# A change to a kernel

A Trainium2 kernel in raw Bass. Each change is traced through the code before it is run; then its result is given, and at the end why.

## The inputs

From the reference program:

~~~python
kernel_name = 'mk_perceiver_d4_seqx_r8_a6d029'
~~~

The reference program's inputs, by name, type and shape:

~~~text
x: float32 [32, 32, 128]
ctx_1024: float32 [32, 257, 128]
fside_Bx16xSxS2_0: float32 [32, 16, 32, 257]
mask_BxS2_bk1: bool [32, 257]
L0_xattn_Wk: float32 [128, 128]
L0_xattn_Wv: float32 [128, 128]
L0_xattn_bv: float32 [128]
L0_xattn_Wq: float32 [128, 128]
L0_xattn_bq: float32 [128]
L0_xattn_Wo: float32 [128, 128]
L0_xattn_bo: float32 [128]
L0_attn_Wq: float32 [128, 128]
L0_attn_Wk: float32 [128, 128]
L0_attn_Wv: float32 [128, 128]
L0_attn_Wg: float32 [128, 128]
L0_attn_Wo: float32 [128, 128]
L0_attn_gamma: float32 [128]
L0_attn_beta: float32 [128]
L0_ffn_Wg: float32 [128, 8]
L0_ffn_Ws1: float32 [128, 256]
L0_ffn_Ws3: float32 [128, 256]
L0_ffn_Ws2: float32 [256, 128]
L0_ffn_We1: float32 [8, 128, 256]
L0_ffn_We3: float32 [8, 128, 256]
L0_ffn_We2: float32 [8, 256, 128]
L1_xattn_Wq: float32 [128, 1024]
L1_xattn_Wkv: float32 [128, 2048]
L1_xattn_Wo: float32 [1024, 128]
L1_xattn_bo: float32 [128]
L1_attn_wq: float32 [128, 128]
L1_attn_wk: float32 [32, 128]
L1_attn_wv: float32 [32, 128]
L1_attn_wo: float32 [128, 128]
L1_ffn_gate_w: float32 [128, 4]
L1_ffn_gate_b: float32 [4]
L1_ffn_dp_w1: float32 [128, 64]
L1_ffn_dp_b1: float32 [64]
L1_ffn_dp_w2: float32 [64, 1]
L1_ffn_dp_b2: float32 [1]
L1_ffn_ew1: float32 [4, 128, 256]
L1_ffn_eb1: float32 [4, 256]
L1_ffn_ew2: float32 [4, 256, 128]
L1_ffn_eb2: float32 [4, 128]
L2_xattn_Wq: float32 [128, 128]
L2_xattn_Wk: float32 [128, 128]
L2_xattn_Wv: float32 [128, 128]
L2_xattn_Wo: float32 [128, 128]
L2_xattn_W1: float32 [512, 128]
L2_xattn_b1: float32 [512]
L2_xattn_W2: float32 [128, 512]
L2_xattn_b2: float32 [128]
L2_xattn_g1: float32 [128]
L2_xattn_be1: float32 [128]
L2_xattn_g2: float32 [128]
L2_xattn_be2: float32 [128]
L2_attn_Wq: float32 [128, 128]
L2_attn_bq: float32 [128]
L2_attn_Wk: float32 [128, 128]
L2_attn_bk: float32 [128]
L2_attn_Wv: float32 [128, 128]
L2_attn_bv: float32 [128]
L2_attn_Wo: float32 [128, 128]
L2_attn_bo: float32 [128]
L2_attn_rel_bias: float32 [32, 16]
L2_attn_W1: float32 [128, 128]
L2_attn_b1: float32 [128]
L2_attn_W2: float32 [128, 128]
L2_attn_b2: float32 [128]
L2_ffn_Wg: float32 [4, 128, 4]
L2_ffn_bg: float32 [4, 4]
L2_ffn_W1: float32 [4, 128, 512]
L2_ffn_b1: float32 [4, 512]
L2_ffn_W2: float32 [4, 512, 128]
L2_ffn_b2: float32 [4, 128]
L3_xattn_Wq: float32 [128, 128]
L3_xattn_bq: float32 [128]
L3_xattn_Wk: float32 [128, 128]
L3_xattn_bk: float32 [128]
L3_xattn_Wv: float32 [128, 128]
L3_xattn_bv: float32 [128]
L3_xattn_Wo: float32 [128, 128]
L3_xattn_bo: float32 [128]
L3_attn_W_qkv: float32 [384, 128]
L3_attn_W_proj: float32 [128, 128]
L3_attn_b_proj: float32 [128]
L3_attn_ln_gamma: float32 [128]
L3_attn_ln_beta: float32 [128]
L3_attn_spatial_centers: float32 [128, 2]
L3_ffn_U1: float32 [128, 32]
L3_ffn_V1: float32 [32, 512]
L3_ffn_b1: float32 [512]
L3_ffn_U2: float32 [512, 32]
L3_ffn_V2: float32 [32, 128]
L3_ffn_b2: float32 [128]
~~~

## The kernel

This version passes the check below. Parts that the changes do not touch are left out, as marked.

~~~python
from contextlib import ExitStack
import concourse.bass as bass
from concourse import mybir
F32 = mybir.dt.float32
I32 = mybir.dt.int32
ALU = mybir.AluOpType
ACT = mybir.ActivationFunctionType
AX = mybir.AxisListType.X
P = 128
B = 32
S = 32
NT = B * S // P
TOK = B * S
KEYS = 257
# ... lines 15 to 17 left out
DK = 8
FQ = P + 1
DH1 = 64
UNIT = 256
# ... lines 22 to 41 left out
    at, spans = 0, {}
# ... lines 43 to 50 left out
ROWS = ["l0x_bo", "l0a_gamma", "l0a_beta", "l1x_bo", "l1f_b2_0", "l1f_b2_1", "l1f_b2_2", "l1f_b2_3",
# ... lines 52 to 54 left out
SMALL_L1GATE, SMALL_DPB2, SMALL_L2GATE = 0, 4, 8
# ... lines 56 to 66 left out
    def up(self, name, k=1):
        self.n[name] = self.n.get(name, 0) + k
        return self.value(name)
# ... lines 70 to 83 left out
def perceiver(nc, ctxT, ctxN, fside, mask, wpack, wrows, l1x_w, units, relb, x_in, out):
    ctx = ExitStack()
    with ctx:
# ... lines 87 to 92 left out
        XNT = sb("XNT", [P, TOK])
# ... lines 94 to 97 left out
        ACC = sb("ACC", [P, NT, P])
        ACCB = sb("ACCB", [P, NT, P])
        CTX = sb("CTX", [P, 2, 2592])
        WB = sb("WB", [P, 2, WCOLS])
# ... lines 102 to 104 left out
        SM = sb("SM", [P, 1456])
# ... lines 106 to 109 left out
        PS = ctx.enter_context(nc.psum_tensor("PS", [P, 8, 512], F32))
        PSF = PS[:, :, :].rearrange("p b n -> p (b n)")
        def w(name):
            a, n = SPANS[name]
            return W[:, a:a + n]
        def row(name):
            return RB[:, ROWS.index(name), :]
# ... lines 117 to 120 left out
        def col(name, n=1):
            a = SPANS["cols"][0] + COLS[name]
            return W[:, a:a + n]
# ... lines 124 to 152 left out
        sig = {n: ctx.enter_context(nc.semaphore(n)) for n in names}
# ... lines 154 to 221 left out
        c_select = ACCB[:, 4:8, :].rearrange("p t n -> p (t n)")
# ... lines 223 to 228 left out
        second = SM[:, 728:736]
# ... lines 230 to 249 left out
        g_l = SM[:, 200:264]
# ... lines 251 to 256 left out
        g_h = ar(5120, TOK)
        g_z = SM[:, 408:480].rearrange("p (j t) -> p j t", j=9)
# ... lines 259 to 263 left out
        def _(sp):
# ... lines 265 to 314 left out
            def l1_load(b, k, free):
# ... lines 316 to 322 left out
                src = ctxN[bass.ds(b, 1), 2 * P:KEYS, :].rearrange("j p f -> (j p) f").broadcast_to([P, FQ])
# ... lines 324 to 331 left out
            load_units("l1f")
# ... lines 333 to 388 left out
        def _(pe):
# ... lines 390 to 401 left out
            def keep_clock(k, times, cols=512):
                for _ in range(times):
                    pe.matmul(PS[:, k, 0:cols], ident, W[:, 0:cols], start=True, stop=True, skip_group_check=True)
# ... lines 405 to 407 left out
            def x_written(hh, k):
                pe.wait_ge(sig[("x_half_a", "x_half_d")[hh]], k)
# ... lines 410 to 427 left out
            def ff(layer, src, gates=None, second=False, close=True):
                gated = LAYERS_FF[layer][0]
                u0, nu = FF_UNITS[layer]
                def up(q, hh, first=False):
                    if hh == 0:
                        pe.wait_ge(sig[f"unit_landed{q}"], seen.up(f"unit_landed{q}", 16))
                    for c in range(2):
                        if not first:
                            pe.wait_ge(sig["h_ready"], seen.up("h_ready"))
                        m = pe.matmul(bank(2 * c), WB[:, q, 128 * c:128 * c + 128],
                                      src[:, 512 * hh:512 * hh + 512], start=True, stop=True)
                        if gated:
                            m = pe.matmul(bank(2 * c + 1), WB[:, q, UNIT + 128 * c:UNIT + 128 * c + 128],
                                          src[:, 512 * hh:512 * hh + 512], start=True, stop=True)
                        m.then_inc(sig["up_ready"], 1)
# ... lines 443 to 452 left out
                if not second:
                    half_taken(0)
                if gated and not second:
                    half_taken(1)
                up(0, 0, first=True)
                if not gated and not second:
                    half_taken(1)
                if gates:
                    gates()
# ... lines 462 to 494 left out
            keep_clock(2, 3, 256)
# ... lines 496 to 588 left out
            keep_clock(2, 2)
            pe.wait_ge(sig["w_l0"], 16)
            turn(XN)
            for t in range(NT):
                if t % 4 == 0:
                    half_taken(t // 4)
                if t in (2, 3):
                    x_written(t - 2, 1)
# ... lines 597 to 600 left out
            keep_clock(4, 3)
# ... lines 602 to 626 left out
            keep_clock(2, 2)
            turn(XN)
            x_written(0, 2)
# ... lines 630 to 634 left out
            m.then_inc(sig["gate_mm"], 1)
            ff("l0f", XNT, lambda: keep_clock(5, 5), second=True)
            keep_clock(2, 2)
# ... lines 638 to 739 left out
            def c_hide(half, groups):
                for g in groups:
                    r = slice(32 * g, 32 * g + 32)
                    for b in range(4):
                        pe.matmul(c_out_at(half, b, g).rearrange("p (m k) -> p m k", k=32), ident[r, r],
                                  w("causal")[r].unsqueeze(1).broadcast_to([32, 16, 32]), start=True, stop=False,
# ... lines 746 to 790 left out
            def c_spread(half):
                pe.wait_ge(sig["c_rec_taken"], seen.up("c_rec_taken"))
                if half == 0:
                    pe.wait_ge(sig["c_select"], seen.up("c_select"))
                for tt in range(4):
                    m = pe.matmul(PS[:, 4 * half + 1, P * tt:P * tt + P], c_select[0:64, P * tt:P * tt + P],
# ... lines 797 to 808 left out
            def self_attention(q, k, v, o, wrote, causal, bias=None):
# ... lines 810 to 813 left out
                first, second = (0, 1), (2, 3)
# ... lines 815 to 834 left out
                hide(0, second)
                c_scores(0, second, query, causal)
# ... lines 837 to 839 left out
                keep_clock(4, 1)
                keep_clock(5, 1)
# ... lines 842 to 844 left out
                x_written(0, wrote)
                x_written(1, wrote)
                hide(1, second)
                c_scores(1, second, query, causal)
# ... lines 849 to 857 left out
                if bias:
                    pe.wait_ge(sig["bias_ready"], bias)
# ... lines 860 to 870 left out
                keep_clock(2, 1)
# ... lines 872 to 935 left out
            taken("c_select")
            self_attention("l1a_q", "l1a_k", 0, "l1a_o", 3, True)
            turn(XN)
            x_written(0, 4)
            for t in range(NT):
                if t % 4 == 0:
# ... lines 942 to 959 stand in the diff
                def x_keys(k, first=False):
                    pe.wait_ge(sig[f"ctx_landed{k}"], seen.up(f"ctx_landed{k}", 32 if biased else 16))
                    if not first:
                        pe.wait_ge(sig["xv_taken"], seen.up("xv_taken"))
# ... lines 964 to 1027 left out
                if biased:
                    pe.wait_ge(sig["rows_landed"], 32)
                    for k, name in enumerate(("l2x_g1", "l2x_be1")):
                        pe.transpose(PS[:, 7, P + P * k:2 * P + P * k], row(name), ident)
# ... lines 1032 to 1072 left out
                if bias:
                    pe.wait_ge(sig["bias_ready"], bias)
# ... lines 1075 to 1081 left out
            keep_clock(2, 1)
            turn(Z)
            ff("l2x", ZT)
            keep_clock(2, 9)
# ... lines 1086 to 1113 left out
            keep_clock(4, 6)
            seen.up("norm_act", 4)
            seen.up("norm_ready", 4)
            def moe_round(r):
                turn(XN) if r == 0 else turn(ACC, "down_used")
                src = XNT if r == 0 else ZT
                def gates():
# ... lines 1121 to 1123 left out
                    m.then_inc(sig["gate_mm"], 1)
                ff("l2f", src, gates, close=r == 3)
            for r in range(4):
                moe_round(r)
            keep_clock(2, 2)
# ... lines 1129 to 1133 left out
            keep_clock(2, 1)
# ... lines 1135 to 1164 left out
            x_written(0, 6)
            x_written(1, 6)
# ... lines 1167 to 1192 left out
        def _(act):
            seen = Tally(act)
            def f(o, i, fn=ACT.Identity, **k):
                return act.activation(o, i, fn, **k)
            def prepare(fn):
                f(SM[:, 592:593], ident[:, 0:1], fn).then_inc(sig["act_ran"], 1)
                act.wait_ge(sig["act_ran"], seen.up("act_ran"))
            def norm(src, dst, eps=eps_col):
                prepare(ACT.Sqrt)
                def root(hh):
                    act.wait_ge(sig["var_ready"], seen.up("var_ready"))
                    f(SD[:, 0, 4 * hh:4 * hh + 4], MV[:, 4 * hh:4 * hh + 4, 1], ACT.Sqrt, bias=eps)\
                        .then_inc(sig["std_ready"], 1)
                    act.wait_ge(sig["std_ready"], seen.up("std_ready"))
                def tile(t):
                    f(dst[:, t, :], src(t), bias=SD[:, 2, t:t + 1], scale=SD[:, 1, t:t + 1])\
# ... lines 1209 to 1217 left out
            def turned(dst, then=None, carried=False, **affine):
                act.wait_ge(sig["turned"], seen.up("turned"))
                seen.up("turned")
                f(dst[:, 0:512], PS[:, 0, :], **affine).then_inc(sig["turned_a"], 1)
                act.wait_ge(sig["turned_a"], seen.up("turned_a"))
                if carried:
                    act.copy(flat(X)[:, 0:512], PS[:, 6, :]).then_inc(sig["x_half_a"], 1)
# ... lines 1225 to 1231 stand in the diff
                    if gated:
                        for c in range(2):
                            act.wait_ge(sig["up_ready"], seen.up("up_ready"))
                            if not landed:
                                act.wait_ge(sig["h_ready"], seen.up("h_ready"))
                            f(f_s[c], PS[:, 2 * c, :], fn).then_inc(sig["act_half"], 1)
                            act.wait_ge(sig["act_half"], seen.up("act_half"))
                        return
                    for c in range(2):
                        act.wait_ge(sig["up_ready"], seen.up("up_ready"))
                        if c == 0 and not landed:
                            act.wait_ge(sig["down_ready"], seen.up("down_ready"))
                        f(f_h[hh][:, c, :], PS[:, 2 * c, :], fn,
# ... lines 1245 to 1250 stand in the diff
                trips = (nu - 2) // 2
                if trips > 0:
                    def body(i):
                        for q in (1, 0):
                            for hh in range(2):
                                half(q, hh)
                    per = {"up_ready": 8, "act_half": 8, "h_ready": 8} if gated else \
                        {"up_ready": 8, "h_ready": 8, "down_ready": 4}
                    seen.loop(trips, per, body)
                half(1, 0)
                half(1, 1)
                if nu % 2:
                    half(0, 0)
                    half(0, 1)
                if gated:
                    seen.up("h_ready", 2)
                    seen.up("down_ready", 2 * nu)
                else:
                    seen.up("down_ready", 2)
# ... lines 1270 to 1278 left out
            prepare(ACT.Exp)
            act.wait_ge(sig["lin_ready"], seen.up("lin_ready"))
            f(l0_qt[:, 0:512], PS[:, 2, :], bias=col("l0x_bq")).then_inc(sig["lin_taken"], 1)
# ... lines 1282 to 1285 left out
            f(l0_qp[:, 0:512], PS[:, 4, :], scale=float(P) ** -0.5).then_inc(sig["lin_taken"], 1)
            act.wait_ge(sig["lin_taken"], seen.up("lin_taken"))
            def l0_exp(s):
# ... lines 1289 to 1291 left out
                f(l0_p[s % 4], PS[:, s % 2, 0:KEYS], ACT.Exp, bias=l0_neg[s % 4], accum_out=l0_sum[s % 4])\
# ... lines 1293 to 1318 left out
            turned(XNT[:, :], ACT.Exp, True)
            le = ar(2048, 2048).rearrange("p (t n) -> p t n", t=NT)
            lvg = ar(4096, 2048).rearrange("p (c t n) -> p t c n", c=2, t=NT)
            for hh in range(2):
# ... lines 1323 to 1325 left out
                f(le[:, t4, :], PS[:, b4, 0:256], ACT.Exp).then_inc(sig["act_ran"], 1)
# ... lines 1327 to 1332 left out
            def weight_products(m_out):
                dst, scale = ((y_A, float(DH1) ** -0.5), (y_M, 1.0))[m_out]
                for k in range(4):
                    act.wait_ge(sig["y_w_ready"], seen.up("y_w_ready"))
                    f(dst[:, 4 * k:4 * k + 4, :], PS[:, 2 + k, :].rearrange("p (h n) -> p h n", h=4),
                      scale=scale).then_inc(sig["y_w_taken"], 1)
# ... lines 1339 to 1345 left out
            act.wait_ge(sig["gate_mm"], seen.up("gate_mm"))
            f(g_e, PS[:, 6, 0:64], ACT.Sigmoid).then_inc(sig["gate_act"], 1)
            act.wait_ge(sig["gate_act"], seen.up("gate_act"))
            ff("l0f")
            norm(tile_of(X), XN)
            turned(XNT[:, :], ACT.Exp)
# ... lines 1352 to 1359 left out
            def y_exp(k, first):
# ... lines 1361 to 1364 left out
                f(y_P[q], y_C, ACT.Exp).then_inc(sig["yexp"], 1)
# ... lines 1366 to 1370 left out
            def y_last_exp(first):
# ... lines 1372 to 1374 left out
                f(y_pl, y_lc, ACT.Exp).then_inc(sig["yl_exp"], 1)
# ... lines 1376 to 1410 left out
            def c_keys(bank, at, batches, heads):
                dst = c_kb[:, P * at:P * (at + batches)].rearrange("p (n h k) -> p h n k", n=batches, h=4)
                of = PS[:, bank, 0:32 * batches].rearrange("p (n k) -> p n k", n=batches)
                for h in heads:
                    name = "ck_taken" if h == 3 else "act_ran"
                    f(dst[:, h], of, scale=w("mask4")[:, h:h + 1]).then_inc(sig[name], 1)
                    act.wait_ge(sig[name], seen.up(name))
            def c_exp(u):
                act.wait_ge(sig["c_shift"], seen.up("c_shift"))
                f(c_p[u], c_p[u], ACT.Exp).then_inc(sig["c_exp"], 1)
# ... lines 1421 to 1433 left out
            def self_attention(scale, second_norm=False):
                norm(carried_tile, XN)
                turned(XNT[:, :])
                if second_norm:
                    act.wait_ge(sig["second_var"], 1)
                    f(second, second, ACT.Sqrt, bias=eps_col).then_inc(sig["second_std"], 1)
                    act.wait_ge(sig["second_std"], 1)
                prepare(ACT.Exp)
                act.wait_ge(sig["ck_ready"], seen.up("ck_ready"))
                c_keys(0, 0, 8, range(4))
                for half in range(2):
# ... lines 1445 to 1449 left out
                    f(c_q[:, 512 * half:512 * half + 512], PS[:, 4, :], scale=scale).then_inc(sig["cq_taken"], 1)
# ... lines 1451 to 1471 left out
                c_turned(6, 2)
                c_turned(7, 3)
                c_sums(1)
                c_weighed(1)
# ... lines 1476 to 1494 stand in the diff
                    .then_inc(sig["kv_taken_a"], 1)
            def cross(bk):
                def x_keys(k):
                    act.wait_ge(sig["xk_ready"], seen.up("xk_ready"))
                    f(x_k[k % 2], PS[:, 0, 0:KEYS], bias=col(bk) if bk else 0.0).then_inc(sig["xk_taken"], 1)
# ... lines 1500 to 1508 left out
                def x_exp(q, g):
                    if g < 2:
                        act.wait_ge(sig["xmax"], seen.up("xmax"))
                    src, scale = (PS[:, x_bank(g), 0:KEYS], 1.0) if bk else (x_s[q][:, g, :], -1.0)
                    f(x_p[q][:, g, :], src, ACT.Exp, bias=x_neg[q][:, g:g + 1], scale=scale,
# ... lines 1514 to 1543 left out
            turned(XNT[:, :], ACT.Exp)
            cross(None)
            norm(carried_tile, Z)
            turned(ZT[:, :], LAYERS_FF["l2x"][1], scale=z_scale, bias=z_shift)
            ff("l2x")
            norm(tile_of(ACC), Z)
            norm(tile_of(X), XN)
            turned(XNT[:, :], ACT.Exp)
            act.wait_ge(sig["lin_ready"], seen.up("lin_ready"))
            for k in (0, 2):
                if k:
                    act.wait_ge(sig["lin_ready"], seen.up("lin_ready", 2))
                f(staged(k), PSF[:, TOK + TOK * k:2 * TOK + TOK * k].rearrange("p (u x) -> p u x", u=H),
                  bias=col("l2a_b" + "qkv"[k])).then_inc(sig["pair_staged"], 1)
# ... lines 1558 to 1567 left out
            for h in (0, 1):
                name = "ck_taken" if h else "act_ran"
                f(dst[:, h], of, scale=w("mask4")[:, h:h + 1]).then_inc(sig[name], 1)
# ... lines 1571 to 1591 left out
            f(OT[:, 0:512], PS[:, 2, :], bias=col("l2a_b1")).then_inc(sig["lin_taken"], 1)
# ... lines 1593 to 1595 left out
            def gate_exp():
                act.wait_ge(sig["gate_shift"], seen.up("gate_shift"))
                f(g_e[:, 0:32], g_e[:, 0:32], ACT.Exp).then_inc(sig["gate_act"], 1)
                act.wait_ge(sig["gate_act"], seen.up("gate_act"))
                prepare(LAYERS_FF["l2f"][1])
            for r in range(4):
                turned(XNT[:, :] if r == 0 else ZT[:, :], LAYERS_FF["l2f"][1])
                ff("l2f", gate_exp)
            norm(tile_of(X), XN)
            turned(XNT[:, :], ACT.Exp)
# ... lines 1606 to 1613 left out
            for hh in range(2):
                for c in range(4):
                    act.wait_ge(sig["up_ready"], seen.up("up_ready"))
                    f(r_h[hh][c], PS[:, r_up[hh][c], :], LAYERS_FF["l3f"][1],
                      bias=WB[:, c // 2, 3 * UNIT + c % 2:3 * UNIT + c % 2 + 1]).then_inc(sig["h_ready"], 1)
# ... lines 1619 to 1626 left out
        def _(dve):
            seen = Tally(dve)
            def tt(o, a, b, op):
                return dve.tensor_tensor(o, a, b, op)
# ... lines 1631 to 1679 left out
            def rank_gates(E, low):
                pairs = NT * E * E
                v = lambda a: a[:, 0:pairs].rearrange("p (t e j) -> p t e j", t=NT, e=E)
                gl = g_l[:, 0:NT * E].rearrange("p (t e) -> p t e", t=NT)
                other = gl.unsqueeze(2).broadcast_to([P, NT, E, E])
                own = gl.unsqueeze(3).broadcast_to([P, NT, E, E])
                lw = low.rearrange("p (e j) -> p e j", e=E).unsqueeze(1).broadcast_to([P, NT, E, E])
                tt(v(g_a), other, own, ALU.is_equal).then_inc(sig["dve_ran"], 1)
                dve.wait_ge(sig["dve_ran"], seen.up("dve_ran"))
                tt(v(g_a), v(g_a), lw, ALU.mult).then_inc(sig["dve_ran"], 1)
                dve.wait_ge(sig["dve_ran"], seen.up("dve_ran"))
                tt(v(g_b), other, own, ALU.is_gt).then_inc(sig["dve_ran"], 1)
                dve.wait_ge(sig["dve_ran"], seen.up("dve_ran"))
                tt(v(g_a), v(g_a), v(g_b), ALU.add).then_inc(sig["dve_ran"], 1)
                dve.wait_ge(sig["dve_ran"], seen.up("dve_ran"))
                rk = g_rank[:, 0:NT * E]
                dve.tensor_reduce(rk, g_a[:, 0:pairs].rearrange("p (m j) -> p m j", j=E), AX, ALU.add)\
                    .then_inc(sig["dve_ran"], 1)
                dve.wait_ge(sig["dve_ran"], seen.up("dve_ran"))
            def share(E, weights):
# ... lines 1700 to 1703 left out
                dve.tensor_reduce(g_m, rk, AX, ALU.add).then_inc(sig["dve_ran"], 1)
# ... lines 1705 to 1707 left out
                tt(f_w[:, :, 0:E], rk, g_m.unsqueeze(2).broadcast_to([P, NT, E]), ALU.mult)\
                    .then_inc(sig["expert_weights"], 1)
                dve.wait_ge(sig["expert_weights"], seen.up("expert_weights"))
            def softmax_gates():
                gl = g_l[:, 0:32].rearrange("p (t e) -> p t e", t=NT)
                ge = g_e[:, 0:32].rearrange("p (t e) -> p t e", t=NT)
                dve.tensor_reduce(g_m, gl, AX, ALU.max).then_inc(sig["dve_ran"], 1)
                dve.wait_ge(sig["dve_ran"], seen.up("dve_ran"))
                tt(ge, gl, g_m.unsqueeze(2).broadcast_to([P, NT, 4]), ALU.subtract).then_inc(sig["gate_shift"], 1)
                dve.wait_ge(sig["gate_shift"], seen.up("gate_shift"))
            def ff(layer, into=ACC, middle=None):
                gated, _, weighed = LAYERS_FF[layer]
                u0, nu = FF_UNITS[layer]
# ... lines 1721 to 1760 left out
                else:
                    per = {"down_ready": 4, "down_used": 4, "dve_ran": 12}
                    if layer == "l2f":
# ... lines 1764 to 1772 left out
                    elif layer == "l1f":
# ... lines 1774 to 1779 left out
                    elif layer == "l2x":
# ... lines 1781 to 1791 left out
            dve.memset(SM[:, 500:501], 1.0).then_inc(sig["dve_ran"], 1)
# ... lines 1793 to 1806 left out
            for s in range(L0_TURNED):
                dve.tensor_copy(l0_cT[s][:, :, 2 * P:KEYS], c_lastT[:, 4 * s:4 * s + 4].unsqueeze(2))\
# ... lines 1809 to 1813 left out
            dve.tensor_scalar(l0_qt[:, 512:1024], PS[:, 3, :], col("l0x_bq"), None, ALU.add)\
# ... lines 1815 to 1834 left out
            def l0_value_bias(hh):
                dve.wait_ge(sig["lin_ready"], 4 + hh + 1)
                dve.tensor_scalar(l0_ct[:, 512 * hh:512 * hh + 512], PS[:, 7 - 6 * hh, :], col("l0x_bv"), None, ALU.add)\
# ... lines 1838 to 1872 left out
                dve.tensor_scalar(lq[:, t4, :], PS[:, b4, 0:256], 0.0, None, ALU.max).then_inc(sig["dve_ran"], 1)
# ... lines 1874 to 1883 left out
            r1, r2 = SM[:, 600:728], SM[:, 728:856]
            dve.tensor_reduce(r1, qk.rearrange("p (m d) -> p m d", d=DK), AX, ALU.add).then_inc(sig["dve_ran"], 1)
            dve.wait_ge(sig["dve_ran"], seen.up("dve_ran"))
            dve.wait_ge(sig["l0a_ksum"], seen.up("l0a_ksum"))
            tt(v3(qs), PSF[:, 0:1024].rearrange("p (t n) -> p t n", t=NT), lq[:, :, 0:128], ALU.mult)\
                .then_inc(sig["dve_ran"], 1)
            dve.wait_ge(sig["dve_ran"], seen.up("dve_ran"))
            dve.tensor_reduce(r2, qs.rearrange("p (m d) -> p m d", d=DK), AX, ALU.add).then_inc(sig["dve_ran"], 1)
            dve.wait_ge(sig["dve_ran"], seen.up("dve_ran"))
            dve.tensor_scalar(r2, r2, 1e-6, None, ALU.add).then_inc(sig["dve_ran"], 1)
# ... lines 1894 to 1898 left out
            tt(lv.rearrange("p (m d) -> p m d", d=DK), lv.rearrange("p (m d) -> p m d", d=DK),
                   r1.unsqueeze(2).broadcast_to([P, 128, DK]), ALU.mult).then_inc(sig["dve_ran"], 1)
# ... lines 1901 to 1914 left out
            seen.up("gate_mm")
            dve.wait_ge(sig["gate_act"], seen.up("gate_act"))
            dve.tensor_copy(g_l, g_e).then_inc(sig["dve_ran"], 1)
            dve.wait_ge(sig["dve_ran"], seen.up("dve_ran"))
            rank_gates(8, w("rank_low8"))
            dve.tensor_scalar(g_rank, g_rank, 2.0, None, ALU.is_lt).then_inc(sig["dve_ran"], 1)
            dve.wait_ge(sig["dve_ran"], seen.up("dve_ran"))
            share(8, g_e)
            dve.tensor_scalar(f_w[:, :, 0:8], f_w[:, :, 0:8], 1.0 / 3.0, None, ALU.mult).then_inc(sig["dve_ran"], 1)
# ... lines 1924 to 1927 left out
            ff("l0f", into=X)
# ... lines 1929 to 1931 left out
            dve.tensor_scalar(y_hi, MK[:, :, :], 10.0, -5.0, ALU.mult, ALU.add).then_inc(sig["dve_ran"], 1)
# ... lines 1933 to 1953 left out
            def y_norm(k, first):
# ... lines 1955 to 1964 left out
                tt(y_U, t[:, :, 0:P], y_r.unsqueeze(2).broadcast_to([P, HG, P]), ALU.mult).then_inc(sig["yu_taken"], 1)
# ... lines 1966 to 1988 left out
            def c_shift(u):
                dve.wait_ge(sig["c_scores"], seen.up("c_scores"))
                src = PSF[:, 512 * u:512 * u + 512].rearrange("p (m k) -> p m k", k=32)
                dve.tensor_reduce(c_max[u], src, AX, ALU.max).then_inc(sig["dve_ran"], 1)
                dve.wait_ge(sig["dve_ran"], seen.up("dve_ran"))
                tt(c_p[u].rearrange("p (m k) -> p m k", k=32), src, c_max[u].unsqueeze(2).broadcast_to([P, 16, 32]),
# ... lines 1995 to 2044 left out
                c_close(1, pairs)
            layernorm(carried_tile, XN, True)
            turned(XNT[:, :])
# ... lines 2048 to 2057 stand in the diff
            dve.tensor_scalar(z(1), z(0), -1.0, None, ALU.mult).then_inc(sig["dve_ran"], 1)
            dve.wait_ge(sig["dve_ran"], seen.up("dve_ran"))
            tt(z(1), z(0), z(1), ALU.max).then_inc(sig["gate_entropy"], 1)
# ... lines 2061 to 2067 stand in the diff
            dve.wait_ge(sig["dve_ran"], seen.up("dve_ran"))
            dve.tensor_scalar(z(0), z(0), 0.0, 1.0, ALU.max, ALU.min).then_inc(sig["dve_ran"], 1)
            dve.wait_ge(sig["dve_ran"], seen.up("dve_ran"))
            dve.tensor_scalar(z(0), z(0), 3.0, 1.0, ALU.mult, ALU.add).then_inc(sig["dve_ran"], 1)
            dve.wait_ge(sig["dve_ran"], seen.up("dve_ran"))
            dve.tensor_scalar(z(1), z(0), 1.5, 1.0, ALU.is_ge, ALU.add).then_inc(sig["dve_ran"], 1)
            dve.wait_ge(sig["dve_ran"], seen.up("dve_ran"))
            dve.tensor_scalar(z(4), z(0), 2.5, None, ALU.is_gt).then_inc(sig["dve_ran"], 1)
            dve.wait_ge(sig["dve_ran"], seen.up("dve_ran"))
            tt(z(1), z(1), z(4), ALU.add).then_inc(sig["dve_ran"], 1)
            dve.wait_ge(sig["dve_ran"], seen.up("dve_ran"))
            dve.tensor_scalar(z(4), z(0), 3.5, None, ALU.is_ge).then_inc(sig["dve_ran"], 1)
# ... lines 2080 to 2095 stand in the diff
            def take_queries(bq):
                dve.wait_ge(sig["xq_mm"], seen.up("xq_mm"))
                scale = float(DK) ** -0.5
                if bq:
                    ins = dve.tensor_scalar(x_q, PSF[:, 1024:2048], col(bq), scale, ALU.add, ALU.mult)
                else:
                    ins = dve.tensor_scalar(x_q, PSF[:, 1024:2048], scale, None, ALU.mult)
                ins.then_inc(sig["xq_ready"], 1)
                dve.wait_ge(sig["xq_ready"], seen.up("xq_ready"))
            def cross(biased, bv):
                dve.wait_ge(sig["last_ready"], seen.up("last_ready"))
                if biased:
                    dve.tensor_copy(z_scale, PS[:, 7, P:P + 1]).then_inc(sig["dve_ran"], 1)
                    dve.tensor_copy(z_shift, PS[:, 7, 2 * P:2 * P + 1]).then_inc(sig["dve_ran"], 1)
# ... lines 2110 to 2112 left out
                def x_max(k, pair):
                    q = k % 2
                    dve.wait_ge(sig["xs_ready"], seen.up("xs_ready"))
                    if biased:
                        if pair == 0:
                            dve.wait_ge(sig[f"ctx_landed{k}"], seen.up(f"ctx_landed{k}", 32))
                        dve.memset(SM[:, 502:503], 0.0)
                        for g in (pair, pair + 2):
                            ins = dve.tensor_tensor_reduce(
                                out=x_s[q][:, g, :], in0=PS[:, x_bank(g), 0:KEYS], in1=c_F[k][:, g, :], scale=-1.0,
# ... lines 2123 to 2142 left out
                def x_tail(b, q, first=False):
# ... lines 2144 to 2146 left out
                    m4 = w("mask4").unsqueeze(2).broadcast_to([P, 4, 32])
# ... lines 2148 to 2192 left out
                if bv:
                    dve.tensor_scalar(OT[:, :], OT[:, :], col(bv), None, ALU.add).then_inc(sig["x_out"], 1)
# ... lines 2195 to 2204 left out
            tt(flat(ACC), PSF[:, 3072:4096], flat_rows("l2x_b2"), ALU.add).then_inc(sig["acc_ready"], 1)
            dve.wait_ge(sig["acc_ready"], seen.up("acc_ready"))
            ff("l2x")
# ... lines 2208 to 2224 left out
            dve.tensor_scalar(staged(1), PSF[:, 2048:3072].rearrange("p (u x) -> p u x", u=H), col("l2a_bk"), None,
                              ALU.add).then_inc(sig["pair_staged_d"], 1)
            dve.wait_ge(sig["pair_staged_d"], 1)
            def kv_take(b, n, k, values=True):
                dve.wait_ge(sig["kv_ready"], 2 * n + 1)
                dve.tensor_scalar(kv_k(b), PS[:, k, 0:KEYS], col("l3x_bk"), None, ALU.add).then_inc(sig["kv_taken"], 1)
# ... lines 2231 to 2239 left out
            dve.tensor_copy(c_q[:, 0:512].rearrange("p (m c) -> p m c", c=H), pair_part(0)[:, 0:32, :])                .then_inc(sig["dve_ran"], 1)
# ... lines 2241 to 2256 left out
            dve.tensor_scalar(OT[:, 512:1024], PS[:, 3, :], col("l2a_b1"), None, ALU.add)\
# ... lines 2258 to 2273 left out
            dve.tensor_copy(flat(ACC), flat(XN)).then_inc(sig["dve_ran"], 1)
            dve.wait_ge(sig["dve_ran"], seen.up("dve_ran"))
            for r in range(4):
                if r:
                    turned(ZT[:, :])
                dve.wait_ge(sig["gate_mm"], seen.up("gate_mm"))
                gb = small[:, SMALL_L2GATE + 4 * r:SMALL_L2GATE + 4 * r + 4].unsqueeze(1).broadcast_to([P, NT, 4])
                tt(g_l[:, 0:32].rearrange("p (t e) -> p t e", t=NT),
                       PS[:, 6, 0:32].rearrange("p (t e) -> p t e", t=NT), gb, ALU.add).then_inc(sig["dve_ran"], 1)
                dve.wait_ge(sig["dve_ran"], seen.up("dve_ran"))
                softmax_gates()
                rank_gates(4, w("rank_low4"))
                dve.tensor_scalar(g_rank[:, 0:32], g_rank[:, 0:32], 2.0, None, ALU.is_lt).then_inc(sig["dve_ran"], 1)
                dve.wait_ge(sig["dve_ran"], seen.up("dve_ran"))
                dve.wait_ge(sig["gate_act"], seen.up("gate_act"))
# ... lines 2289 to 2292 left out
                ff("l2f", into, middle=lambda: expert_biases(into))
# ... lines 2294 to 2299 left out
            tt(second, MV[:, :, 1], SD[:, 1, :], ALU.mult).then_inc(sig["dve_ran"], 1)
            dve.wait_ge(sig["dve_ran"], seen.up("dve_ran"))
            tt(second, second, SD[:, 1, :], ALU.mult).then_inc(sig["second_var"], 1)
            dve.wait_ge(sig["second_var"], 1)
            turned(XNT[:, :])
            def second_root():
                dve.wait_ge(sig["second_std"], 1)
                dve.reciprocal(second, second).then_inc(sig["second_root"], 1)
# ... lines 2308 to 2326 left out
        def _(pool):
            seen = Tally(pool)
            pool.wait_ge(sig["l0_rows_landed1"], 16)
            pool.dma_start(RB[:, 0:1, :], wrows[:, 0:1, :].rearrange("a r n -> (a) r n").broadcast_to([P, 1, P]))\
                .then_inc(sig["rows_landed"], 16)
            for j in range(4):
                src = ctxN[:, 2 * P:KEYS, 0:P].rearrange("(s j) o f -> j (o s) f", j=4)[j:j + 1]
                pool.dma_start(l0_last[32 * j:32 * j + 32], src.broadcast_to([32, L0X_STEPS, P]))\
                    .then_inc(sig["relb_landed"], 16)
            def bias(name):
# ... lines 2337 to 2343 left out
            bias("l0x_bo")
            pool.wait_ge(sig["l0_rows_landed0"], 32)
            pool.wait_ge(sig["relb_landed"], 64)
            for g in ("l0", "l1", "l2", "l3"):
                a, cols = SPANS["group_" + g]
                if g == "l1":
                    pool.dma_start(RB[:, 1:, :], wrows[:, 1:, :].rearrange("a r n -> (a) r n")
                                   .broadcast_to([P, len(ROWS) - 1, P])).then_inc(sig["rows_landed"], 16)
                    pool.dma_start(MK[:, 0:2, :], mask[0:2 * P, :].rearrange("(c p) b -> p c b", c=2))\
                        .then_inc(sig["mask_landed"], 16)
                    pool.dma_start(MK[:, 2, :], mask[2 * P:KEYS, :].broadcast_to([P, B]))\
                        .then_inc(sig["mask_landed"], 16)
                pool.dma_start(W[:, a:a + cols], wpack[:, a:a + cols]).then_inc(sig["w_" + g], 16)
            for j in range(4):
                pool.dma_start(r_raw[32 * j:32 * j + 32], relb.broadcast_to([32, 512])).then_inc(sig["relb_landed"], 16)
# ... lines 2359 to 2367 left out
            seen.up("expert_weights")
            def pair_bias_table():
                pool.wait_ge(sig["relb_landed"], 128)
                pool.wait_ge(sig["w_l2"], 16)
                for j in range(4):
                    r = slice(32 * j, 32 * j + 32)
                    pool.tensor_copy(r_by_bucket[r], r_raw[r].rearrange("p (k m j) -> p j m k", k=32, m=4)[:, j])\
                        .then_inc(sig["pool_ran"], 1)
                    seen.up("pool_ran")
                pool.wait_ge(sig["pool_ran"], seen.up("pool_ran", 0))
                hot = w("onehot").rearrange("p (k u) -> p k u", k=32)
                for m in range(4):
                    pool.tensor_tensor(r_rows, hot, r_by_bucket[:, m].unsqueeze(1).broadcast_to([P, 32, 32]), ALU.mult)\
                        .then_inc(sig["pool_ran"], 1)
                    pool.wait_ge(sig["pool_ran"], seen.up("pool_ran"))
                    for half in (16, 8, 4, 2, 1):
                        o = r_rows[:, :, 0:half] if half > 1 else r_small.unsqueeze(2)
                        pool.tensor_tensor(o, r_rows[:, :, 0:half], r_rows[:, :, half:2 * half], ALU.add)\
                            .then_inc(sig["pool_ran"], 1)
                        pool.wait_ge(sig["pool_ran"], seen.up("pool_ran"))
                    pool.tensor_copy(r_table[:, P * m:P * m + P].rearrange("p (h k) -> p h k", h=4),
                                     r_small.unsqueeze(1).broadcast_to([P, 4, 32])).then_inc(sig["pool_ran"], 1)
                    pool.wait_ge(sig["pool_ran"], seen.up("pool_ran"))
# ... lines 2391 to 2393 left out
            pool.tensor_copy(VW[:, 3, :].rearrange("p (c r) -> p c r", c=4),
                             w("l3f_u1")[:, 0:32].unsqueeze(1).broadcast_to([P, 4, 32])).then_inc(sig["pool_ran"], 1)
            seen.up("pool_ran")
            for k, of in enumerate((w("l1a_v"), w("l3a_v"), ident)):
                pool.tensor_copy(VW[:, k, :].rearrange("p (h g d) -> p h g d", h=4, g=HG),
# ... lines 2399 to 2404 stand in the diff
                if k == 0:
                    pool.wait_ge(sig["yl_exp"], seen.up("yl_exp"))
                if not (first and k < 2):
                    pool.wait_ge(sig["yu_taken"], seen.up("yu_taken"))
                pool.wait_ge(sig[f"ctx_landed{k}"], seen.up(f"ctx_landed{k}", 48))
                pool.tensor_tensor(y_T[k % 2], y_last[k].unsqueeze(1).broadcast_to([P, HG, FQ]),
                                   y_pl[:, :, k].unsqueeze(2).broadcast_to([P, HG, FQ]), ALU.mult)\
# ... lines 2412 to 2418 left out
            def spread_values():
                for tt in range(4):
                    pool.tensor_copy(c_select[0:64, P * tt:P * tt + P].rearrange("p (g h d) -> p g h d", g=HG, h=4),
                                     ident[0:64, 0:64].rearrange("p (g t h) -> p g t h", g=HG, t=4)[:, :, tt]
                                     .unsqueeze(3).broadcast_to([64, HG, 4, DK]))                        .then_inc(sig["c_select" if tt == 3 else "pool_ran"], 1)
                    seen.up("c_select" if tt == 3 else "pool_ran")
                each = w("head_mask")[:, 0:32].rearrange("p (h d) -> p h d", h=4).unsqueeze(1).broadcast_to([P, 64, 4, DK])
                for half in range(2):
                    pool.wait_ge(sig["cv_taken"], seen.up("cv_taken"))
                    of = c_vc[:, 512 * half:512 * half + 512].rearrange("p (m d) -> p m d", d=DK)
                    pool.tensor_tensor(c_vb[:, 2048 * half:2048 * half + 2048].rearrange("p (m h d) -> p m h d", h=4, d=DK),
                                       of.unsqueeze(2).broadcast_to([P, 64, 4, DK]), each, ALU.mult)\
                        .then_inc(sig["c_vb_ready"], 1)
# ... lines 2432 to 2438 stand in the diff
                    we = f_w[:, :, e:e + 1].broadcast_to([P, NT, P])
                    dst = ACCB if e == 0 else Z
                    pool.tensor_tensor(dst[:, :, :], rows_t(name), we, ALU.mult).then_inc(sig["pool_ran"], 1)
                    pool.wait_ge(sig["pool_ran"], seen.up("pool_ran"))
                    if e:
                        ins = pool.tensor_tensor(ACCB[:, :, :], ACCB[:, :, :], Z[:, :, :], ALU.add)
                        name = "bias_ready" if e == 3 else "pool_ran"
# ... lines 2446 to 2449 left out
            def spread(extra):
                pool.wait_ge(sig["xq_ready"], seen.up("xq_ready"))
                m16 = w("mask16").unsqueeze(2).broadcast_to([P, H, 32])
                def x_queries(b, q, first):
                    if not first:
                        pool.wait_ge(sig["xs_ready"], seen.up("xs_ready", 2))
                    qv = x_q[:, bass.ds(b * 32, 32)].unsqueeze(1).broadcast_to([P, H, 32])
# ... lines 2457 to 2459 left out
                fold = w("fold").unsqueeze(1).broadcast_to([P, HG, 32])
                def x_sums(q, a):
# ... lines 2462 to 2464 left out
                    pool.tensor_tensor(x_m[q][:, :, a, :], fold, by.unsqueeze(2).broadcast_to([P, HG, 32]),
                                       ALU.mult).then_inc(sig["xsum_spread"], 1)
                    seen.up("xsum_spread")
                def x_tail(b, q, spread=None):
                    pool.wait_ge(sig["xt_ready"], seen.up("xt_ready", 3))
                    pool.tensor_tensor(x_u[:, 0:2, :], x_t[q][:, 0:2, :], x_t[q][:, 2:4, :], ALU.add)\
                        .then_inc(sig["pool_ran"], 1)
                    seen.up("pool_ran")
                    if spread is not None:
                        x_sums(spread, 0)
                    pool.wait_ge(sig["pool_ran"], seen.up("pool_ran", 0))
                    pool.tensor_tensor(x_u[:, 2, :], x_u[:, 0, :], x_u[:, 1, :], ALU.add).then_inc(sig["pool_ran"], 1)
                    seen.up("pool_ran")
                    if spread is not None:
                        x_sums(spread, 1)
                    pool.wait_ge(sig["pool_ran"], seen.up("pool_ran", 0))
# ... lines 2481 to 2493 left out
                seen.loop(B // 2 - 2, {"xexp": 2 * HG, "xs_ready": 4, "xsum_spread": 4, "xqb": 2, "xt_ready": 6,
                                       "pool_ran": 4, "x_out": 2},
# ... lines 2496 to 2503 left out
            bias("l2x_be2")
# ... lines 2505 to 2518 left out
            for h in range(4):
                pool.tensor_scalar(keys[:, :, h], of, w("mask4")[:, h:h + 1], None, ALU.mult)\
                    .then_inc(sig["ck_taken_p" if h == 3 else "pool_ran"], 1)
                if h < 3:
                    seen.up("pool_ran")
# ... lines 2524 to 2536 left out
            bias("l3x_bo")
            spread(True)
            normed(16)
            pool.tensor_tensor(x_shift, row("l3a_lnb"), row("l3a_bp"), ALU.add).then_inc(sig["pool_ran"], 1)
            seen.up("pool_ran")
            pool.wait_ge(sig["second_root"], 1)
            pool.tensor_tensor(Z[:, :, :], XN[:, :, :], second.unsqueeze(2).broadcast_to([P, NT, P]), ALU.mult)\
                .then_inc(sig["pool_ran"], 1)
            pool.wait_ge(sig["pool_ran"], seen.up("pool_ran"))
            pool.tensor_tensor(Z[:, :, :], Z[:, :, :], rows_t("l3a_lng"), ALU.mult).then_inc(sig["pool_ran"], 1)
            pool.wait_ge(sig["pool_ran"], seen.up("pool_ran"))
            pool.tensor_tensor(Z[:, :, :], Z[:, :, :], x_shift.unsqueeze(1).broadcast_to([P, NT, P]), ALU.add)\
                .then_inc(sig["pool_ran"], 1)
            pool.wait_ge(sig["pool_ran"], seen.up("pool_ran"))
# ... lines 2551 to 2557 left out
            bias("l3f_b2")
    return nc
def kernel(**inputs):
# ... lines 2561 to 2568 left out
        at, n = SPANS[name]
# ... lines 2570 to 2581 left out
    for E in (8, 4):
        e = np.arange(E)
        put(f"rank_low{E}", np.broadcast_to((e[None, :] < e[:, None]).astype(f).reshape(1, -1), (P, E * E)))
# ... lines 2585 to 2594 left out
    put("l1f_dp1", a["L1_ffn_dp_w1"])
    put("l1f_dp2", a["L1_ffn_dp_w2"])
# ... lines 2597 to 2615 left out
        at = SPANS["cols"][0] + COLS[name]
# ... lines 2617 to 2624 left out
    put_col("l1f_dpb1", a["L1_ffn_dp_b1"][:, None])
# ... lines 2626 to 2638 left out
    small = rows[0, ROWS.index("small")]
    small[SMALL_L1GATE:SMALL_L1GATE + 4] = a["L1_ffn_gate_b"]
    small[SMALL_DPB2:SMALL_DPB2 + 1] = a["L1_ffn_dp_b2"]
    small[SMALL_L2GATE:SMALL_L2GATE + 16] = a["L2_ffn_bg"].reshape(-1)
# ... lines 2643 to 2660 left out
    for e in range(4):
        unit(FF_UNITS["l1f"][0] + e, a["L1_ffn_ew1"][e], None, a["L1_ffn_eb1"][e], a["L1_ffn_ew2"][e])
# ... lines 2663 to 2704 left out
~~~

## The check

Each version is built for the chip and then run in the instruction-level simulator with its race detector on. The run must end, and the outputs must be finite and agree with the reference within bounds. A version can fail by a data race, a semaphore race, a deadlock, NaN or inf, wrong values, a read of memory that it has not written, or a refusal by the build. The simulator fills memory that was never written with NaN and refuses most reads of bytes that still belong to an earlier tile.

## Change 1, to the kernel above

~~~diff
--- before.py
+++ after.py
@@ -942,18 +942,19 @@
                     half_taken(t // 4)
                 m = pe.matmul(PS[:, 6, 4 * t:4 * t + 4], XNT[:, P * t:P * t + P], w("l1f_gate"),
                               start=True, stop=True)
+            m.then_inc(sig["gate_mm"], 1)
             for hh in range(2):
-                m = pe.matmul(PS[0:64, 2 + hh, :], w("l1f_dp1"), XNT[:, 512 * hh:512 * hh + 512],
+                m = pe.matmul(PS[0:64, 4 + hh, :], w("l1f_dp1"), XNT[:, 512 * hh:512 * hh + 512],
                               start=True, stop=True)
             m.then_inc(sig["gate_mm"], 1)
-            keep_clock(4, 1)
-            pe.wait_ge(sig["gate_hidden"], seen.up("gate_hidden"))
-            x_written(1, 4)
-            for t in range(NT):
-                m = pe.matmul(PS[:, 7, t:t + 1], g_h[0:64, P * t:P * t + P], w("l1f_dp2")[0:64, :],
-                              start=True, stop=True)
-            m.then_inc(sig["gate_mm"], 1)
-            ff("l1f", XNT, lambda: keep_clock(5, 3), second=True)
+            def entropy():
+                pe.wait_ge(sig["gate_hidden"], seen.up("gate_hidden"))
+                x_written(1, 4)
+                for t in range(NT):
+                    m = pe.matmul(PS[:, 7, t:t + 1], g_h[0:64, P * t:P * t + P], w("l1f_dp2")[0:64, :],
+                                  start=True, stop=True)
+                m.then_inc(sig["gate_mm"], 1)
+            ff("l1f", XNT, entropy, second=True)
             keep_clock(2, 2)
             def cross(kname, vname, biased, src, bias=None):
                 sel = w("head_mask")[:, 0:32]
@@ -1225,7 +1226,7 @@
                     act.wait_ge(sig["x_half_a"], seen.up("x_half_a"))
                 if then:
                     prepare(then)
-            def ff(layer, gates=None):
+            def ff(layer, gates=None, between=None):
                 gated, fn, _ = LAYERS_FF[layer]
                 nu = FF_UNITS[layer][1]
                 def half(q, hh, landed=False):
@@ -1245,6 +1246,8 @@
                                  bias=WB[:, q, 3 * UNIT + c:3 * UNIT + c + 1]).then_inc(sig["h_ready"], 1)
                         act.wait_ge(sig["h_ready"], seen.up("h_ready"))
                 half(0, 0, True)
+                if between:
+                    between()
                 half(0, 1, not gated)
                 if gates:
                     gates()
@@ -1476,19 +1479,20 @@
             self_attention(float(DK) ** -0.5)
             norm(carried_tile, XN)
             turned(XNT[:, :], ACT.Exp, True)
-            act.wait_ge(sig["gate_mm"], seen.up("gate_mm"))
-            f(g_h[0:64, :], PSF[0:64, 1024:2048], ACT.Relu, bias=col("l1f_dpb1")[0:64, :])\
+            act.wait_ge(sig["gate_mm"], seen.up("gate_mm", 2))
+            f(g_h[0:64, :], PSF[0:64, 2048:3072], ACT.Relu, bias=col("l1f_dpb1")[0:64, :])\
                 .then_inc(sig["gate_hidden"], 1)
             act.wait_ge(sig["gate_hidden"], seen.up("gate_hidden"))
-            act.wait_ge(sig["gate_entropy"], seen.up("gate_entropy"))
-            f(g_z[:, 2, :], g_z[:, 1, :], ACT.Exp, scale=-1.0).then_inc(sig["gate_act"], 1)
-            act.wait_ge(sig["gate_act"], seen.up("gate_act"))
-            f(g_z[:, 3, :], g_z[:, 2, :], ACT.Ln, bias=SM[:, 500:501]).then_inc(sig["gate_act"], 1)
-            act.wait_ge(sig["gate_act"], seen.up("gate_act"))
             act.wait_ge(sig["gate_shift"], seen.up("gate_shift"))
             f(g_e[:, 0:32], g_e[:, 0:32], ACT.Exp).then_inc(sig["gate_act"], 1)
             act.wait_ge(sig["gate_act"], seen.up("gate_act"))
-            ff("l1f")
+            def entropy():
+                act.wait_ge(sig["gate_entropy"], seen.up("gate_entropy"))
+                f(g_z[:, 2, :], g_z[:, 1, :], ACT.Exp, scale=-1.0).then_inc(sig["gate_act"], 1)
+                act.wait_ge(sig["gate_act"], seen.up("gate_act"))
+                f(g_z[:, 3, :], g_z[:, 2, :], ACT.Ln, bias=SM[:, 500:501]).then_inc(sig["gate_act"], 1)
+                act.wait_ge(sig["gate_act"], seen.up("gate_act"))
+            ff("l1f", between=entropy)
             def kv_take(n):
                 act.wait_ge(sig["kv_ready"], 24 + 2 * n + 2)
                 act.copy(kv_v(8 + n), PS[:, 2 * (n % 3) + 1, 0:256].rearrange("p (c n) -> p c n", c=2))\
@@ -2048,10 +2052,17 @@
             attend()
             layernorm(carried_tile, XN, True)
             turned(XNT[:, :], True)
+            small = row("small")
+            z = lambda j: g_z[:, j, :]
+            dve.wait_ge(sig["gate_mm"], seen.up("gate_mm"))
+            gb = small[:, SMALL_L1GATE:SMALL_L1GATE + 4].unsqueeze(1).broadcast_to([P, NT, 4])
+            tt(g_l[:, 0:32].rearrange("p (t e) -> p t e", t=NT),
+                   PS[:, 6, 0:32].rearrange("p (t e) -> p t e", t=NT), gb, ALU.add).then_inc(sig["dve_ran"], 1)
+            dve.wait_ge(sig["dve_ran"], seen.up("dve_ran"))
+            softmax_gates()
+            rank_gates(4, w("rank_low4"))
             dve.wait_ge(sig["gate_mm"], seen.up("gate_mm", 2))
             ps = PS[:, 7, 0:NT]
-            small = row("small")
-            z = lambda j: g_z[:, j, :]
             dve.tensor_scalar(z(0), ps, small[:, SMALL_DPB2:SMALL_DPB2 + 1], None, ALU.add)\
                 .then_inc(sig["dve_ran"], 1)
             dve.wait_ge(sig["dve_ran"], seen.up("dve_ran"))
@@ -2061,7 +2072,7 @@
             dve.wait_ge(sig["gate_entropy"], seen.up("gate_entropy"))
             dve.tensor_scalar(z(0), z(0), 0.0, None, ALU.max).then_inc(sig["dve_ran"], 1)
             dve.wait_ge(sig["dve_ran"], seen.up("dve_ran"))
-            dve.wait_ge(sig["gate_act"], seen.up("gate_act", 2))
+            dve.wait_ge(sig["gate_act"], seen.up("gate_act", 3))
             tt(z(0), z(0), z(3), ALU.add).then_inc(sig["dve_ran"], 1)
             dve.wait_ge(sig["dve_ran"], seen.up("dve_ran"))
             dve.tensor_scalar(z(0), z(0), 0.5, 1.0 / 1.5, ALU.subtract, ALU.mult).then_inc(sig["dve_ran"], 1)
@@ -2080,16 +2091,9 @@
             dve.wait_ge(sig["dve_ran"], seen.up("dve_ran"))
             tt(z(1), z(1), z(4), ALU.add).then_inc(sig["dve_ran"], 1)
             dve.wait_ge(sig["dve_ran"], seen.up("dve_ran"))
-            gb = small[:, SMALL_L1GATE:SMALL_L1GATE + 4].unsqueeze(1).broadcast_to([P, NT, 4])
-            tt(g_l[:, 0:32].rearrange("p (t e) -> p t e", t=NT),
-                   PS[:, 6, 0:32].rearrange("p (t e) -> p t e", t=NT), gb, ALU.add).then_inc(sig["dve_ran"], 1)
-            dve.wait_ge(sig["dve_ran"], seen.up("dve_ran"))
-            softmax_gates()
-            rank_gates(4, w("rank_low4"))
             rk = g_rank[:, 0:32].rearrange("p (t e) -> p t e", t=NT)
             tt(rk, rk, z(1).unsqueeze(2).broadcast_to([P, NT, 4]), ALU.is_lt).then_inc(sig["dve_ran"], 1)
             dve.wait_ge(sig["dve_ran"], seen.up("dve_ran"))
-            dve.wait_ge(sig["gate_act"], seen.up("gate_act"))
             share(4, g_e)
             dve.wait_ge(sig["x_half_a"], 4)
             ff("l1f", into=X, middle=lambda: expert_biases(X))
@@ -2399,6 +2403,10 @@
                                  of.rearrange("p (g h d) -> p h g d", g=HG, h=4))\
                     .then_inc(sig["c_select" if k == 2 else "pool_ran"], 1)
                 seen.up("c_select" if k == 2 else "pool_ran")
+            pool.wait_ge(sig["pool_ran"], seen.up("pool_ran", 0))
+            pool.wait_ge(sig["c_select"], seen.up("c_select", 0))
+            pool.wait_ge(sig["expert_weights"], 1)
+            pair_bias_table()
             normed(5)
             bias("l1x_bo")
             def y_last_values(k, first):
@@ -2432,7 +2440,6 @@
                     pool.wait_ge(sig["c_vb_ready"], seen.up("c_vb_ready"))
             spread_values()
             pool.wait_ge(sig["c_out"], seen.up("c_out", 2))
-            pair_bias_table()
             def expert_bias(names):
                 pool.wait_ge(sig["expert_weights"], seen.up("expert_weights"))
                 for e, name in enumerate(names):
~~~

### Trace

1. The diff, hunk by hunk.
- PE, l1f gate: the logits matmuls (bank 6) get their own `gate_mm` increment. The `l1f_dp1` products move from banks 2, 3 to banks 4, 5. `keep_clock(4, 1)` and `keep_clock(5, 3)` go. The `gate_hidden` wait, `x_written(1, 4)`, the bank 7 matmuls and the last `gate_mm` move into `entropy`, passed to `ff` as `gates`.
- ACT `ff`: new argument `between`, called after `half(0, 0, True)`.
- ACT l1f: waits `gate_mm` by 2, reads `PSF[0:64, 2048:3072]`, does the gate Exp first, and does the entropy Exp and Ln in `between`.
- DVE l1f: logits, `softmax_gates` and `rank_gates` come before the entropy chain; the `gate_act` waits 2 and 1 become one of 3.
- Pool: `pair_bias_table()` moves from after the l1a `c_out` wait to before `normed(5)`, with three waits in front.

2. Addresses of the moved PSUM operand. Bank width is 512, so `PS[0:64, 4 + hh, :]` is PSF 2048:2560 and 2560:3072. ACT reads `PSF[0:64, 2048:3072]`, exactly those two banks on 64 partitions. Each matmul output is 512 fp32, one bank. Shape and partitions match; `start=True` clears bits only in those banks.

3. `gate_mm` by hand. l0f leaves 1. The l1f PE increments are now 2 (logits), 3 (hidden), 4 (entropy).
- ACT waited for 1 in l0f, now `seen.up("gate_mm", 2)` gives 3: both dp1 matmuls done.
- DVE did `seen.up("gate_mm")` in l0f (1), then 2, then `seen.up("gate_mm", 2)` gives 4.
- In l2f, DVE's next wait is 5, and PE's first l2f increment makes 5. The printed l2f ACT part waits on `gate_shift`, not `gate_mm`.
All increments come from one engine, and the Trainium skill's TensorE page states that matmuls start and complete in program order. No count can be met by a wrong increment.

4. `gate_act` by hand. l0f Sigmoid gives 1. l1f: gate Exp 2, entropy Exp 3, Ln 4. ACT waits for each value in that order. DVE held 1, now waits for 4 before it reads `z(3)`. The later `share(4, g_e)` reads the Exp of `g_e`, which was increment 2, so the removed single wait is covered. l2f then continues from 4 on both sides.

5. Does deferring `entropy` close a cycle? PE: `up(0, 0, first=True)` needs only `unit_landed0` for its matmuls, and increments `up_ready` twice. Then it waits `gate_hidden`. ACT increments `gate_hidden` after `gate_mm` 3, which was issued before `ff`. ACT next waits `gate_shift`, which DVE increments after `gate_mm` 2 alone. ACT then takes `half(0, 0)` with `up_ready`, and waits `gate_entropy` in `between`. DVE needs `gate_mm` 4, which PE reaches after `gate_hidden` and `x_half_d` 4; that second signal belongs to the carried `turned`, before all this on DVE. PE's next `h_ready` waits are met by `half(0, 0)`, already done before `between`. Every wait has its source earlier; no cycle.

6. Banks 0 and 2 at `up(0, 0)`. Is bank 2 still being read? The old version placed dp1 there after both `half_taken` waits; now nothing of the gate uses it. `second=True` skips new `half_taken` waits, but the logits loop made them at t = 0 and 4. Those waits follow the ACT and DVE reads of banks 0 and 1. `unit(..., a["L1_ffn_ew1"][e], None, ...)` shows l1f ungated, so banks 1 and 3 are not written by `up`.

7. Banks 4 and 5 at dp1. Readers there in l1a include ACT's `PS[:, 4, :]`. The dp1 matmuls come after `half_taken(1)`, hence after ACT and DVE have both passed the attention, the norm and their turned copies. Pool cannot read PSUM. The removed `keep_clock` writes carry no signal. Later PE writes to 4 or 5 follow PE's `gate_hidden` wait, which comes after ACT's read.

8. Banks 6 and 7 against the down products. DVE reads bank 6 before `gate_shift`; ACT waits for that before `half(0, 0)`, so any `h_ready` of this layer follows it. DVE reads bank 7 before `gate_entropy`; ACT waits for that before `half(0, 1)`. A down product of half 0 could precede that read, and it would matter only in bank 7. The down banks are left out. An outcome there cannot be shown.

9. PE reads `g_h` while ACT may now run `half(0, 0)`. Previously `up_ready` came after the `g_h` reads. Now ACT writes `f_h[0][:, c, :]` with no order against PE's read of `g_h = ar(5120, TOK)`. Does `f_h[0]` overlap 5120:6144 of the arena? The definition is left out. Likewise `rank_gates` now writes `g_a`, `g_b` while ACT writes `g_h`; their definitions are left out too. The open question stands, with nothing printed that shows an overlap.

10. DVE values across the new order. `g_rank` must now survive the z chain. Before, `z(1)` had to survive `rank_gates` and meet `g_rank` in the `is_lt`, so z(1) and `g_rank` are disjoint. `g_z` is SM 408:480, `g_l` is 200:264; z(0), z(2), z(3) and z(4) against `g_rank` depend on left-out lines. `g_m` is recomputed in `share`. `small` and `z` are defined before first use.

11. DVE chain waits. Every step in `softmax_gates` and `rank_gates` waits on its own signal, and the first z op waits `gate_mm` 4. `g_e` is written by DVE before `gate_shift`, exponentiated in place by ACT, and read in `share` after `gate_act` 4. The Ln bias `SM[:, 500:501]` was set to 1.0 at the start. Neither row nor scalar operand changes kind.

12. Pool's moved block. Waits: `pool_ran` with k = 0 and `c_select` with k = 0 wait for Pool's own completed VW copies. `expert_weights` 1 comes from `share(8, g_e)`, which does not depend on this Pool code in the printed lines. The tally already counts it, so the later `expert_bias` wait is still 2. `relb_landed` 128 is 64 + 64, all issued by Pool earlier; `w_l2` is likewise issued earlier. So inputs are present and no deadlock shows.

13. Storage of the table and scratch. The old position ran beside the l1a tail and l1f without an order against them until `expert_weights`, so the `r_*` buffers had to avoid the l1f scratch, which is also the l0f scratch by name (`g_*`, `f_*`). `r_raw` had to last from the start. New exposure: `r_rows`, `r_small`, `r_by_bucket` against l1x buffers (`y_*`), and `r_table` surviving l1x and l1a. Those definitions are left out, so this cannot be settled. The wait for `expert_weights` keeps the block clear of the l0 attention.

14. Weighing. All visible counts, banks and waits agree, and no cycle exists. The riskiest new access with a printed close is the bank 4/5 write, closed by `half_taken(t // 4)`; the bank 7 reuse closes partly on ACT's `gate_entropy` wait before `half(0, 1)`. What remains is arena or scratch aliasing (steps 9, 10, 13), which would show as a data race or as wrong values, possible but unsupported by a printed line. The forecast is a pass.

Verdict before the run: it passes the check (chance of passing: 66 in 100).

### Result

The version passed the check. It also gave the right result on a Trainium2 chip.

## Why change 1 passed

A near version failed with a data race:

~~~text
RaceCondition: Serialization hazard (Pool instruction with Q7 core 2 reading SBUF partitions 32-47 then Pool instruction with Q7 core 0 reading SBUF partitions 32-47): the earlier instruction is Pool instruction #29 and engine Pool is only synchronized with Pool instructions through #25 when the current instruction issues; two Q7 cores both reading, or both writing, the same 16 SBUF partitions at the same time can corrupt data and hang the Pool engine (seen on trn2 hardware). Make the Pool engine wait for the earlier instruction's completion before it issues the current one.
Earlier instruction:
[cut]
~~~

From that version to this one:

~~~diff
--- before.py
+++ after.py
@@ -2404,4 +2404,6 @@
                     .then_inc(sig["c_select" if k == 2 else "pool_ran"], 1)
                 seen.up("c_select" if k == 2 else "pool_ran")
+            pool.wait_ge(sig["pool_ran"], seen.up("pool_ran", 0))
+            pool.wait_ge(sig["c_select"], seen.up("c_select", 0))
             pool.wait_ge(sig["expert_weights"], 1)
             pair_bias_table()
~~~

The place most easily broken is the early `pair_bias_table()` on Pool. Its first loop copies `r_raw[r]` with `r = slice(32 * j, 32 * j + 32)`, and the Q7 cores count from the operand's start partition. For j = 1 core 0 therefore reads partitions 32-47. The `VW` copies just before it span all 128 partitions, so there core 2 reads 32-47.

The deciding rule comes from the message: two Q7 cores must not both read, or both write, the same 16 partitions at once. The GPSIMD page of the Trainium skill adds that consecutive Pool instructions are no barrier between cores.

The near version had only `pool.wait_ge(sig["expert_weights"], 1)`, beside the DMA waits inside the function. None shows that Pool's own copies are complete. Its message names #29, with Pool synchronized only through #25. That gap fits the four copies, `VW[:, 3, :]` and k = 0 to 2; the later instruction is likely the j = 1 copy. The passing version waits on `pool_ran` and, for the k = 2 copy, on `c_select`, so both signals of those copies are covered.

At the old position, the printed `pool.wait_ge(sig["c_vb_ready"], seen.up("c_vb_ready"))` and the `c_out` wait stood before the call and likely gave that protection.

The trace in hindsight. The forecast was right. Steps 3 to 5 recount correctly: `gate_mm` reaches 4, `gate_act` 4, and no cycle closes. Step 12 saw that the two added waits cover Pool's `VW` copies, but gave no reason they are needed: the change from 128-partition operands to 32-partition ones starting at 32, 64 and 96 was never checked. Step 14 named banks 4 and 5 as the riskiest access instead.

Steps 8, 9, 10 and 13 rested on left-out lines. The pass shows no race or wrong value from bank 7, `f_h`, `g_rank` or the `r_*` buffers in this version, and the chip run gave the right result.

To carry over. When a Pool block with operands starting at different partitions moves behind full-width Pool instructions, check that Pool has waited for the completion of those instructions (or drained) before the block, since the same 16 partitions can pass to another Q7 core.
